# Two conditioned transformer layers: modulated normalization, attention and MLP

A Trainium2 kernel in raw Bass, and a series of changes to it. Each change is traced through the code, then its result is given.

At build time `plan()` simulates the streams of `steps()` on PE, ACT, DVE, Pool and SP, and returns a fixed `ORDER` per engine and a `BANK` out of seven PSUM banks for each PE product except `pv`. Each engine then walks its own `ORDER` list and waits on semaphores such as `bank_full`, `bank_free`, `split`, `parts_ready` and `stacked`. SP loads the weights up front, with `load_rest(1)` issued inside its loop, and passes Q and K through DRAM scratch into stacked bf16 rows in `QS` and `KS`. Large weights are split into high and low parts by `wsplit`, ACT writing the high part and DVE or Pool the low part. Attention runs over 16 groups of four heads, where `pv` accumulates in `OB` and `oT`, `o` and `aT` carry the result to `proj`.

## The inputs

The reference program's inputs, by name, type and shape:

~~~text
x: float32 [2, 512, 144]
cond_1152: float32 [2, 144]
L0_cond_W_qkv: float32 [144, 432]
L0_cond_b_qkv: float32 [432]
L0_cond_W_proj: float32 [144, 144]
L0_cond_b_proj: float32 [144]
L0_cond_W_fc1: float32 [144, 576]
L0_cond_b_fc1: float32 [576]
L0_cond_W_fc2: float32 [576, 144]
L0_cond_b_fc2: float32 [144]
L0_cond_W_ada: float32 [144, 864]
L0_cond_b_ada: float32 [864]
L1_cond_Wq: float32 [144, 144]
L1_cond_Wk: float32 [144, 144]
L1_cond_Wv: float32 [144, 144]
L1_cond_Wp: float32 [144, 144]
L1_cond_bp: float32 [144]
L1_cond_W1: float32 [144, 576]
L1_cond_b1: float32 [576]
L1_cond_W2: float32 [576, 144]
L1_cond_b2: float32 [144]
L1_cond_Wa: float32 [144, 864]
L1_cond_ba: float32 [864]
~~~

## The kernel

This version passes the check below. Parts that the changes do not touch are left out, as marked.

~~~python
import concourse.bass as bass
import concourse.mybir as mybir
from contextlib import ExitStack
F32 = mybir.dt.float32
F32R = mybir.dt.float32r
BF16 = mybir.dt.bfloat16
U32 = mybir.dt.uint32
ALU = mybir.AluOpType
ACT = mybir.ActivationFunctionType
AX = mybir.AxisListType
P = 128
B, T, C = 2, 512, 144
L = 2
H = 16
D = C // H
FF = 4 * C
NT = T // P
R = C - P
NG = 4
HG = H // NG
QK = 2 * C
QKW = [128, 128, QK - 256]
FW = [128, 128, 128, 128, FF - 512]
NF = len(FW)
VW = D + 1
CT = 32
SR = 96
EPS = 1e-6
SCALE = float(D) ** -0.5
NEG = -1e30
GELU_C = 0.7978845608028654
GELU_A = 0.044715
Q_RUNS = [(0, 1, 3), (1, 1, 2), (2, 1, 1)]
K_RUNS = [(0, 3, 1), (0, 2, 1), (0, 1, 1)]
PRODUCTS = 6
MROW = PRODUCTS * D
KROWS = 96
SH, SC, GA = 0, 1, 2
def head_items(l, b):
    return ([("stats", l, b, 0), ("norm", l, b, 0), ("hT", l, b, 0, 1), ("hT", l, b, 0, 0)]
            + [("qk", l, b, c) for c in (2, 0, 1)] + [("v", l, b, i) for i in range(2)])
def tail_items(l, b):
    items = [("aT", l, b, 0), ("aT", l, b, 1), ("proj", l, b, 0), ("proj", l, b, 1),
             ("stats", l, b, 1), ("norm", l, b, 1), ("hT", l, b, 1, 1), ("hT", l, b, 1, 0)]
    for c in range(NF + 2):
        if c < NF:
            items.append(("fc1", l, b, c))
        if c >= 1 and c - 1 < NF:
            items.append(("tanh", l, b, c - 1))
        if c >= 2:
            items.append(("gate", l, b, c - 2))
    return items + [("fc2", l, b, 0), ("fc2", l, b, 1)]
SIDE = ([("acol", 0, 0), ("wsplit", 0, 0)] + head_items(0, 0) + head_items(0, 1)
        + tail_items(0, 0) + head_items(1, 0) + tail_items(0, 1) + head_items(1, 1)
        + tail_items(1, 0) + tail_items(1, 1))
WEIGHTS = ([("acol", 0, 1), ("wsplit", 0, 1), ("wsplit", 1, 0), ("wsplit", 1, 1), ("acol", 1, 0), ("acol", 1, 1)]
           + [("agate", l, b) for l in range(L) for b in range(B)])
GROUPS = L * B * NG
BANKS = 7
def keys_of(l, qt):
    return (qt + 1) * P if l else T
def first_query(l, kt):
    return kt * P if l else 0
def steps():
    out = []
    def add(stream, engine, item, ns, *after):
        out.append((stream, engine, item, ns, after))
    cost = {"acol": (800, 350), "agate": (1150, 370), "v": (1000, 370), "proj": (1150, 370), "fc2": (2900, 370)}
    loaded = {("acol", 0, 0): 5500, ("acol", 0, 1): 10000, ("wsplit", 0, 0): 7500, ("wsplit", 0, 1): 12000,
              ("wsplit", 1, 0): 14000, ("wsplit", 1, 1): 16000, ("acol", 1, 0): 18000, ("agate", 0, 0): 9000,
              ("agate", 1, 0): 18000}
    norm = None
    for item in SIDE + WEIGHTS:
        kind, l, *rest = item
        b = rest[0]
        stream = "side" if item in SIDE else "weights"
        if kind in cost:
            after = {"acol": [], "agate": [],
                     "v": [("DVE", ("hT", l, b, 0, 0))],
                     "proj": [("ACT", ("aT", l, b, 0)), ("ACT", ("aT", l, b, 1)), ("POOL", ("agate", l, b))],
                     "fc2": [("DVE", ("gate", l, b, NF - 1))]}[kind]
            add(stream, "PE", item, cost[kind][0], *after, loaded.get(item, 0))
            add(stream, "DVE", item, cost[kind][1], ("PE", item))
            if kind == "agate":
                add(stream, "POOL", item, 3200, ("DVE", item), 66000)
            if kind == "fc2" and l == L - 1:
                add("side", "SP", item, 500, ("DVE", item))
        elif kind == "wsplit":
            add(stream, "ACT", item, 1700, loaded[item])
            if stream == "side":
                add(stream, "DVE", item, 1100, ("ACT", item))
            else:
                add(stream, "POOL", item, 6500 if b else 3500, ("ACT", item), 25000)
        elif kind == "stats":
            k = rest[1]
            last = ("proj", l, b) if k else ("fc2", l - 1, b)
            add("side", "DVE", item, 1500, *([("DVE", (*last, i)) for i in range(2)] if l or k else []))
            add("side", "POOL", item, 960, ("DVE", item))
        elif kind == "norm":
            after = [("POOL", ("stats", *item[1:]))]
            if norm:
                after += [("PE", ("hT", *norm[1:], r)) for r in range(2)]
            norm = item
            add("side", "DVE", item, 1060, *after)
# ... lines 105 to 130 left out
    for g in range(GROUPS):
# ... lines 132 to 141 left out
        for u in range(HG * NT):
            kt = u // HG
            w = T - first_query(l, kt)
            n = g * NT + kt
            add("attend", "PE", ("scores", g, u), w / 2.4 + 60 * l, ("rows", ("mT", g)))
            add("attend", "ACT", ("scores", g, u), w / 1.2 + 60, ("PE", ("scores", g, u)),
                *([("PE", ("pv", (n - 2) // NT, (n - 2) % NT))] if n >= 2 else []))
            if u % HG == HG - 1:
                add("gather", "PE", ("pv", g, kt), w * 1.7 + 140, ("ACT", ("scores", g, u)),
                    *([("ACT", ("oT", g - 1))] if g and kt == 0 else []))
        add("gather", "ACT", ("oT", g), 480, ("PE", ("pv", g, NT - 1)), *([("PE", ("o", g - 1))] if g else []))
        add("gather", "PE", ("o", g), 450, ("ACT", ("oT", g)))
        add("gather", "DVE", ("o", g), 500, ("PE", ("o", g)))
    return out
READER = {"hT": "ACT", "qk": "DVE", "fc1": "ACT", "aT": "ACT", "mT": "ACT", "scores": "ACT"}
ENGINES = ("PE", "ACT", "DVE", "POOL", "SP")
HOLD = {"attend": 3, "max": 3}
OTHERS, CALM = 2, 5
HANDOVER = 150
WINDOW = 0
def plan():
    queues, cost, after, behind, inf = {}, {}, {}, {}, float("inf")
    for stream, engine, item, ns, follows in steps():
        queue = queues.setdefault((engine, stream), [])
        cost[engine, item], after[engine, item] = ns, follows
        for follow in [*follows, *((engine, last) for last in queue[-1:])]:
            if not isinstance(follow, int):
                behind.setdefault(("POOL", follow[1]) if follow[0] == "rows" else follow, []).append((engine, item))
        queue.append(item)
    urgency = {}
    def chain_from(step):
        stack = [step]
        while stack:
            top = stack[-1]
            open_ones = [x for x in behind.get(top, []) if x not in urgency]
            if open_ones:
                stack.extend(open_ones)
            else:
                urgency[top] = cost[top] + HANDOVER * 0 + max([urgency[x] for x in behind.get(top, [])], default=0)
                stack.pop()
    for step in cost:
        if step not in urgency:
            chain_from(step)
    at = {q: 0 for q in queues}
    free = {engine: 0 for engine in ENGINES}
    done, order = {}, {engine: [] for engine in ENGINES}
    bank, before, holder = {}, {}, [(None, None)] * BANKS
    while any(at[q] < len(items) for q, items in queues.items()):
        best = None
        for engine in ENGINES:
            mine_best = []
            for q in queues:
                stream = q[1]
                if q[0] != engine or at[q] == len(queues[q]):
                    continue
                item = queues[q][at[q]]
                ends = []
                for follow in after[engine, item]:
                    if isinstance(follow, int):
                        ends.append(follow)
                    elif follow[0] == "rows":
                        ends.append(done.get(("POOL", follow[1]), inf) + 2000 + HANDOVER)
                    else:
                        ends.append(done.get(follow, inf) + HANDOVER)
                start = max([free[engine], *ends])
                if start == inf:
                    continue
                k = None
                if engine == "PE" and item[0] != "pv":
                    left = [None if i is None else done.get((READER.get(i[0], "DVE"), i)) for i, _ in holder]
                    holds = [s == stream and i is not None and (t is None or t > start)
                             for (i, s), t in zip(holder, left)]
                    group = stream if stream in HOLD else "other"
                    others = [s not in HOLD and i is not None and (t is None or t > start)
                              for (i, s), t in zip(holder, left)]
                    calm = at["PE", "max"] == 0 or at["PE", "attend"] == len(queues["PE", "attend"])
                    used = sum(others) if group == "other" else sum(holds)
                    if used >= HOLD.get(group, CALM if calm else OTHERS):
                        mine = [t for h, t in zip(others if group == "other" else holds, left) if h and t is not None]
                        if not mine:
                            continue
                        start = max(start, min(mine) + HANDOVER)
                    ready = [(0 if i is None else t, n) for n, ((i, _), t) in enumerate(zip(holder, left))
                             if i is None or t is not None]
                    if not ready:
                        continue
                    t, k = min(ready)
                    start = max(start, t + HANDOVER if holder[k][0] else 0)
                mine_best.append((start, -urgency[engine, item], engine, stream, item, k))
            if mine_best:
                first = min(mine_best)[0]
                chosen = min((c for c in mine_best if c[0] <= first + WINDOW), key=lambda c: c[1])
                if best is None or chosen[0] < best[0]:
                    best = chosen
        start, _, engine, stream, item, k = best
        at[engine, stream] += 1
        free[engine] = done[engine, item] = start + cost[engine, item]
        order[engine].append(item)
        if k is not None:
            bank[item] = k
            if holder[k][0]:
                before[item] = holder[k][0]
            holder[k] = (item, stream)
    return order, bank, before
ORDER, BANK, BEFORE = plan()
def ordinals(kinds):
    return {item: n for n, item in enumerate((item for item in SIDE if item[0] in kinds), 1)}
def two_block_kernel(nc, a, out):
    ctx = ExitStack()
    def sb(name, shape, dt=F32):
        return ctx.enter_context(nc.sbuf_tensor(name, shape, dt))
    def ps(name, shape):
        return ctx.enter_context(nc.psum_tensor(name, shape, F32))
    def sem(name):
        return ctx.enter_context(nc.semaphore(name))
    with ctx:
# ... lines 258 to 280 left out
        X = [sb(f"X{b}", [P, NT, C]) for b in range(B)]
# ... lines 282 to 293 left out
        QS = [sb(f"QS{b}", [P, H, T], BF16) for b in range(B)]
        KS = [sb(f"KS{b}", [P, H, T], BF16) for b in range(B)]
        gates = [[sb(f"gates{l}{b}", [P, 2, C]) for b in range(B)] for l in range(L)]
        V = [sb(f"V{b}", [P, NT, H, VW]) for b in range(B)]
# ... lines 298 to 302 left out
        OT = sb("OT", [P, T])
# ... lines 304 to 308 left out
        U = sb("U", [P, NF, T])
# ... lines 310 to 318 left out
        PB = [ps(f"PB{k}", [P, T]) for k in range(BANKS)]
        OB = ps("OB", [P, T])
        def bank_of(item):
            return PB[BANK[item]][:, :]
        scratch = nc.dram_tensor("qk_parts", [L, B, 2, 3, D, H, T], BF16, kind="Internal").ap()
# ... lines 324 to 368 left out
        STATS = ordinals(("stats",))
        NORM = ordinals(("norm",))
        QKN = ordinals(("qk",))
        GATE = ordinals(("gate",))
        HTN = ordinals(("hT",))
        GELU_U = {i: n for n, i in enumerate((i for i in SIDE if i[0] == "fc1" and i[1] == 0), 1)}
        NSTACK = len(Q_RUNS) + len(K_RUNS)
        def full(eng, item):
            eng.wait_ge(bank_full[BANK[item]], nth[item])
        def released(eng, item):
            eng.wait_ge(bank_free[BANK[item]], nth[item])
        def attended(eng, g, kt):
            eng.wait_ge(pv_done, g * NT + kt + 1)
        def before(l, b):
            return (l, 0) if b else (l - 1, 1)
        def lb(g):
            return g // (B * NG), g // NG % B, g % NG * HG
        def by_part(w):
            v = w.rearrange("p (s h d) -> p s d h", s=2, h=H)
            return v[:, :, 0:D - 1, :], v[:, :, D - 1, :]
        def in_part(w):
            return (w[:, 0:2 * P].rearrange("p (s d h) -> p s d h", s=2, h=H),
                    w[:, 2 * P:QK].rearrange("p (s h) -> p s h", s=2))
        def pieces(l, k):
            n = R + 1
            if k:
                s, r = w_fc1_s[l], raw_r[l][1]
                return [(raw[l][1], w_fc1[l][0][:, :], w_fc1[l][1][:, :]), (r, s[0:n, :], s[64:64 + n, :])]
            s, r = w_qkv_s[l], raw_r[l][0]
            out = [*zip(by_part(raw[l][0]), in_part(w_qk[l][0][:, :]), in_part(w_qk[l][1][:, :]))]
            out += [*zip(by_part(r[:, 0:QK]), in_part(s[0:n, 0:QK]), in_part(s[64:64 + n, 0:QK]))]
            return out + [(r[:, QK:], s[0:n, QK:], s[64:64 + n, QK:])]
        def low_values(eng, l, k, link):
            for n, (whole, high, low) in enumerate(pieces(l, k), 1):
                ins = eng.tensor_tensor(low, whole, high.bitcast(F32), ALU.subtract)
                if n < len(pieces(l, k)):
                    link(ins)
            return ins
        block = ctx.enter_context(nc.Block())
        @block.sync
        def _(sp):
            sp.dma_start(cond[:, 0, :], a["cond_1152"][0:P]).then_inc(cond_in, 16)
            sp.dma_start(cond_r[0:R, 0, :], a["cond_1152"][P:C]).then_inc(cond_in, 16)
            row = lambda v: v.rearrange("(a n) -> a n", a=1)
            ada = [("L0_cond_W_ada", "L0_cond_b_ada"), ("L1_cond_Wa", "L1_cond_ba")]
            qkv = [[("L0_cond_W_qkv", i * C) for i in range(3)], [("L1_cond_Wq", 0), ("L1_cond_Wk", 0), ("L1_cond_Wv", 0)]]
            def load_ada(l, k, n=1):
                w, bias = (a[name] for name in ada[l])
                cols = slice(k * 3 * C, (k + n) * 3 * C)
                sp.dma_start(w_ada[l][:, cols], w[0:P, cols]).then_inc(ada_in[l][k], 16)
                sp.dma_start(w_ada_r[l][0:R, cols], w[P:C, cols]).then_inc(ada_in[l][k], 16)
                sp.dma_start(w_ada_r[l][R:R + 1, cols], row(bias)[:, cols]).then_inc(ada_in[l][k], 16)
            def load_x(b):
                sp.dma_start(X[b][:, :, :], a["x"][b].rearrange("(t p) c -> p t c", p=P)).then_inc(x_in[b], 16)
            load_x(0)
            load_ada(0, 0)
            w = a["L0_cond_W_qkv"]
            sp.dma_start(raw[0][0], w[0:P, 0:QK]).then_inc(qkv_in[0], 16)
            sp.dma_start(raw_r[0][0][0:R], w[P:C, :]).then_inc(qkv_in[0], 16)
            sp.dma_start(raw_r[0][0][R:R + 1], row(a["L0_cond_b_qkv"])).then_inc(qkv_in[0], 16)
            sp.dma_start(w_v[0][:, :], w[0:P, QK:3 * C]).then_inc(qkv_in[0], 16)
            load_ada(0, 1)
            load_x(1)
# ... lines 432 to 435 left out
            def load_fc1(l):
                w1, b1 = (a[n] for n in names[l][2:4])
                sp.dma_start(raw[l][1], w1[0:P, :]).then_inc(fc1_in[l], 16)
                sp.dma_start(raw_r[l][1][0:R], w1[P:C, :]).then_inc(fc1_in[l], 16)
                sp.dma_start(raw_r[l][1][R:R + 1], row(b1)).then_inc(fc1_in[l], 16)
            def load_out(l):
                wp, bp, _, _, w2, b2 = (a[n] for n in names[l])
                sp.dma_start(w_proj[l][:, :], wp[0:P, :]).then_inc(proj_in[l], 16)
                sp.dma_start(w_proj_r[l][0:R], wp[P:C, :]).then_inc(proj_in[l], 16)
                sp.dma_start(w_proj_r[l][R:R + 1], row(bp)).then_inc(proj_in[l], 16)
                sp.dma_start(w_fc2[l][:, 0:4, :], w2[0:4 * P, :].rearrange("(c p) n -> p c n", p=P)).then_inc(proj_in[l], 16)
                sp.dma_start(w_fc2[l][0:FW[4], 4, :], w2[4 * P:FF, :]).then_inc(proj_in[l], 16)
                sp.dma_start(w_fc2[l][FW[4]:FW[4] + 1, 4, :], row(b2)).then_inc(proj_in[l], 16)
            def load_rest(part):
                if part == 0:
                    load_fc1(0)
                    for i, name in enumerate(("L1_cond_Wq", "L1_cond_Wk")):
                        sp.dma_start(raw[1][0][:, i * C:(i + 1) * C], a[name][0:P, :]).then_inc(qkv_in[1], 16)
                    for i, name in enumerate(("L1_cond_Wq", "L1_cond_Wk", "L1_cond_Wv")):
                        sp.dma_start(raw_r[1][0][0:R, i * C:(i + 1) * C], a[name][P:C, :]).then_inc(qkv_in[1], 16)
                    sp.dma_start(w_v[1][:, :], a["L1_cond_Wv"][0:P, :]).then_inc(qkv_in[1], 16)
                    load_fc1(1)
                    load_ada(1, 0, 2)
                else:
                    load_out(0)
                    load_out(1)
            load_rest(0)
            for item in ORDER["SP"]:
                kind, *args = item
                if kind == "qk":
                    l, b, c = args
                    sp.wait_ge(parts_ready, QKN[item])
                    if c == 2:
                        for i in range(2):
                            sp.dma_start(scratch[l, b, i, :, D - 1].rearrange("s h t -> h s t"),
# ... lines 471 to 482 left out
                    if l == 0 and c:
                        sp.dma_start(dst[MROW:MROW + 3, :, :],
                                     onesb[0:3, None, :].to_broadcast([3, H, T])).then_inc(stacked[b][0], 16)
                    for i, (h0, h1) in enumerate(((0, HG), (HG, H))):
                        done = stacked[l * B + b][i]
                        row0 = 0
                        for first, n, times in runs:
# ... lines 490 to 492 left out
                            rows = D * n * times
                            sp.dma_start(dst[row0:row0 + rows, h0:h1, :], src).then_inc(done, 16)
                            row0 += rows
                        if l and c == 0:
                            sp.dma_start(dst[MROW:MROW + 3, h0:h1, :],
                                         zerosb[0:3, None, :].to_broadcast([3, h1 - h0, T])).then_inc(done, 16)
                    if (l, b, c) == (0, 0, 1):
                        load_rest(1)
# ... lines 501 to 507 left out
        def _(pool):
            chain = [0]
            def link(ins):
                chain[0] += 1
                ins.then_inc(pool_step, 1)
                pool.wait_ge(pool_step, chain[0])
# ... lines 514 to 533 left out
            def gate_weights(l, b):
                released(pool, ("agate", l, b))
                pool.wait_ge(proj_in[l], 16 * 6)
                pool.wait_ge(gw_filled, 1)
                g = gates[l][b]
                nc.gpsimd.tensor_tensor(g_proj[l][b][:, :], w_proj[l][:, :], g[:, 0, :], ALU.mult)
                nc.gpsimd.tensor_tensor(g_proj_r[l][b][0:R + 1, :], w_proj_r[l][:, :], g[0:R + 1, 0, :], ALU.mult)
                for c in range(NF):
                    w = FW[c] + (c == NF - 1)
                    last = nc.gpsimd.tensor_tensor(g_fc2[l][b][0:w, c, :], w_fc2[l][0:w, c, :], g[0:w, 1, :], ALU.mult)
                last.then_inc(gated, 1)
            for item in ORDER["POOL"]:
                kind, *args = item
# ... lines 547 to 566 left out
                elif kind == "wsplit":
                    l, k = args
                    pool.wait_ge(high_w, 2 * l + k + 1)
                    low_values(nc.gpsimd, l, k, link).then_inc(low_w[2 * l + k], 1)
                    pool.wait_ge(low_w[2 * l + k], 1)
                elif kind == "agate":
# ... lines 573 to 590 left out
        def _(act):
            act.wait_ge(silu_ready, 1)
            nc.scalar.activation(cond[:, 2, :], cond[:, 1, :], ACT.Tanh)
            nc.scalar.activation(cond_r[0:R, 2, :], cond_r[0:R, 1, :], ACT.Tanh).then_inc(th_ready, 1)
            for item in ORDER["ACT"]:
                kind, *args = item
                if kind == "wsplit":
                    l, k = args
                    act.wait_ge(fc1_in[l] if k else qkv_in[l], 48 if k else (96 if l else 64))
                    act.wait_ge(filled if l or k else filled_first, 1)
                    for whole, high, low in pieces(l, k):
                        nc.scalar.activation(high, whole, ACT.Copy)
# ... lines 603 to 641 left out
                elif kind == "oT":
# ... lines 643 to 646 left out
                    if g == 0:
                        act.wait_ge(low_w[2], 1)
                    nc.scalar.activation(OT[:, :], OB[:, :], ACT.Copy).then_inc(o_ready, 1)
                elif kind == "aT":
                    l, b, r = args
                    full(act, item)
                    if (l, b, r) == (0, 0, 1):
                        act.wait_ge(outputs_filled, 1)
                    dst, n = (aT_r[0:R, :], R) if r else (aT[:, :], P)
                    nc.scalar.activation(dst, bank_of(item)[0:n, :], ACT.Copy).then_inc(bank_free[BANK[item]], 1)
# ... lines 657 to 670 left out
                elif kind == "tanh":
                    l, b, c = args
                    act.wait_ge(u_ready, GELU_U[("fc1", l, b, c)])
                    w = FW[c]
                    nc.scalar.activation(U[0:w, c, :], U[0:w, c, :], ACT.Tanh).then_inc(t_ready, 1)
        @block.vector
        def _(dve):
            chain = [0]
            def link(ins):
                chain[0] += 1
                ins.then_inc(dve_step, 1)
                dve.wait_ge(dve_step, chain[0])
            nc.vector.memset(cond_r[:, 3, :], 1.0)
            nc.vector.memset(w_qkv_s[0][:, :].bitcast(F32), 0.0).then_inc(filled_first, 1)
            dve.wait_ge(cond_in, 32)
            nc.vector.tensor_scalar(cond[:, 1, :], cond[:, 0, :], 0.5, None, ALU.mult)
            nc.vector.tensor_scalar(cond_r[0:R, 1, :], cond_r[0:R, 0, :], 0.5, None, ALU.mult).then_inc(silu_ready, 1)
            nc.vector.memset(hT_s[0:32, :].bitcast(F32), 1.0)
            nc.vector.memset(hT_s[32:64, :].bitcast(F32), 0.0)
            nc.vector.memset(hT_s[64:SR, :].bitcast(F32), 1.0)
            dve.wait_ge(th_ready, 1)
            dve.wait_ge(silu_ready, 1)
            nc.vector.scalar_tensor_tensor(cond[:, 3, :], cond[:, 2, :], 1.0, cond[:, 1, :], ALU.add, ALU.mult)
            nc.vector.scalar_tensor_tensor(cond_r[0:R, 3, :], cond_r[0:R, 2, :], 1.0, cond_r[0:R, 1, :],
                                           ALU.add, ALU.mult).then_inc(silu_ready, 1)
            dve.wait_ge(silu_ready, 2)
            for b in range(B):
                nc.vector.tensor_copy(cond_w[:, b, :], cond[:, 3, b:b + 1].to_broadcast([P, P]))
                ins = nc.vector.tensor_copy(cond_wr[:, b, :], cond_r[:, 3, b:b + 1].to_broadcast([R + 1, P]))
            ins.then_inc(wide_ready, 1)
            for b in range(B):
                nc.vector.memset(V[b][:, :, :, D:VW], 1.0)
            nc.vector.memset(OB[:, :], 0.0)
            nc.vector.memset(aT_r[:, :], 1.0).then_inc(outputs_filled, 1)
            last_norm = None
            for item in ORDER["DVE"]:
                kind, *args = item
                bank = bank_of(item) if item in BANK else None
                if kind == "wsplit":
                    dve.wait_ge(high_w, 1)
                    low_values(nc.vector, 0, 0, lambda ins: None).then_inc(low_w[0], 1)
                elif kind == "acol":
                    l, k = args
                    full(dve, item)
                    for dst, n, at0 in ((mod[l], P, 0), (mod_r[l], R, 2 * B)):
                        nc.vector.tensor_copy(dst[:, k, SH, :], bank[0:n, at0:at0 + B])
                        ins = nc.vector.tensor_scalar(dst[:, k, SC, :], bank[0:n, at0 + B:at0 + 2 * B], 1.0, None, ALU.add)
                    ins.then_inc(bank_free[BANK[item]], 1)
                elif kind == "agate":
# ... lines 720 to 723 left out
                elif kind == "stats":
                    l, b, k = args
                    if (l, k) == (0, 0):
                        dve.wait_ge(x_in[b], 16)
                    else:
                        for i in range(2):
# ... lines 730 to 735 left out
                    link(ins)
                    nc.vector.tensor_scalar(veps[:, :], mean[:, :, 1], EPS, None, ALU.add).then_inc(stats_ready, 1)
                elif kind == "norm":
                    l, b, k = args
                    dve.wait_ge(rstd_ready, STATS[("stats", l, b, k)])
                    dve.wait_ge(stats_ready, STATS[("stats", l, b, k)])
                    if last_norm:
                        for r in range(2):
                            full(dve, ("hT", *last_norm[1:], r))
                    last_norm = item
                    for t in range(NT):
                        ins = nc.vector.tensor_scalar(hn[:, t, :], X[b][:, t, :], mean[:, t, 0:1],
                                                      rstd[:, t:t + 1], ALU.subtract, ALU.mult)
                    ins.then_inc(normed, 1)
                elif kind == "hT":
                    l, b, k, r = args
                    released(dve, item)
                    if r:
                        nc.vector.tensor_copy(hT_s[64:64 + R, :], hT_r[:, :])
                        link(nc.vector.tensor_copy(hT_s[0:R, :], hT_r[:, :]))
                        nc.vector.tensor_tensor(hT_s[32:32 + R, :], hT_r[:, :], hT_s[0:R, :].bitcast(F32),
                                                ALU.subtract).then_inc(split, 1)
                    else:
                        link(nc.vector.tensor_copy(hT_p[0][:, :], hT[:, :]))
                        nc.vector.tensor_tensor(hT_p[1][:, :], hT[:, :], hT_p[0][:, :].bitcast(F32),
                                                ALU.subtract).then_inc(split, 1)
                elif kind == "qk":
                    l, b, c = args
                    w = QKW[c]
                    dve.wait_ge(high_ready, QKN[item])
                    if QKN[item] > 1:
                        dve.wait_ge(parts_ready, QKN[item] - 1)
                    hi, mid, lo = (parts[0:w, c, i, :] for i in range(3))
                    nc.vector.tensor_tensor(rest[0:w, :], bank[0:w, :], hi, ALU.subtract).then_inc(bank_free[BANK[item]], 1)
# ... lines 770 to 780 left out
                elif kind == "max":
# ... lines 782 to 784 left out
                    if g >= 2 and u == 0:
                        dve.wait_ge(msplit_ready, g - 1)
                    nc.vector.tensor_reduce(negm[:, g % 2, qt, j:j + 1], bank[:, 0:keys_of(g // (B * NG), qt)],
                                            AX.X, ALU.max, negate=True).then_inc(bank_free[BANK[item]], 1)
                elif kind == "o":
                    g, = args
                    l, b, h = lb(g)
                    full(dve, item)
                    if l == 0 and g % NG == 0:
                        for i in ((1,) if b else (0, 2)):
                            dve.wait_ge(low_w[i], 1)
                    if l and g % NG == 0:
                        full(dve, ("aT", l - 1, b, 1))
                    o = bank[:, :].rearrange("p (t j c) -> p t j c", t=NT, j=HG)
                    link(nc.vector.reciprocal(rden[:, :, :], o[:, :, :, D]))
                    nc.vector.tensor_tensor(at[b][:, :, h * D:(h + HG) * D].rearrange("p t (j d) -> p t j d", j=HG),
                                            o[:, :, :, 0:D], rden[:, :, :, None].to_broadcast([P, NT, HG, D]),
                                            ALU.mult).then_inc(bank_free[BANK[item]], 1)
                elif kind in ("proj", "fc2"):
                    l, b, i = args
                    full(dve, item)
                    x = X[b][:, 2 * i:2 * i + 2, :]
                    ins = nc.vector.tensor_tensor(x, x, bank[:, 0:2 * C].rearrange("p (t c) -> p t c", t=2), ALU.add)
                    ins.then_inc(bank_free[BANK[item]], 1)
                elif kind == "fc1":
                    l, b, c = args
                    w = FW[c]
                    released(dve, item)
                    u = U[0:w, c, :]
                    link(nc.vector.tensor_scalar(u, u, 8 * GELU_C * GELU_A, 2 * GELU_C, ALU.mult, ALU.add))
                    nc.vector.tensor_tensor(u, u, xh[0:w, c, :], ALU.mult).then_inc(u_ready, 1)
                elif kind == "gate":
                    l, b, c = args
                    w = FW[c]
                    if l == 0:
                        dve.wait_ge(t_ready, GELU_U[("fc1", l, b, c)])
                    released(dve, ("fc1", l, b, c))
                    u = U[0:w, c, :]
                    nc.vector.scalar_tensor_tensor(u, u, 1.0, xh[0:w, c, :], ALU.add, ALU.mult).then_inc(g_ready, 1)
        @block.tensor
        def _(pe):
            pe.wait_ge(consts, 2)
            def wide_product(bank, w, w_s, c0, n):
                cols = slice(c0, c0 + n)
                nc.tensor.matmul(bank[0:n, :], w[0][:, cols], hT_p[0][:, :], start=True, stop=False)
                nc.tensor.matmul(bank[0:n, :], w[0][:, cols], hT_p[1][:, :], start=False, stop=False)
                nc.tensor.matmul(bank[0:n, :], w[1][:, cols], hT_p[0][:, :], start=False, stop=False)
                return nc.tensor.matmul(bank[0:n, :], w_s[:, cols], hT_s[:, :], start=False, stop=True)
            for item in ORDER["PE"]:
# ... lines 834 to 838 left out
                if kind == "acol":
                    l, k = args
                    pe.wait_ge(silu_ready, 2)
                    pe.wait_ge(ada_in[l][0 if l else k], 48)
                    for r, n in enumerate((P, R)):
                        for s in range(2):
# ... lines 845 to 849 left out
                elif kind == "agate":
                    l, b = args
                    pe.wait_ge(wide_ready, 1)
                    for k in range(2):
                        pe.wait_ge(ada_in[l][0 if l else k], 48)
                        c0 = (3 * k + GA) * C
                        o = bank[:, k * C:(k + 1) * C]
# ... lines 857 to 859 left out
                elif kind == "hT":
                    l, b, k, r = args
                    pe.wait_ge(normed, NORM[("norm", l, b, k)])
                    for t in range(NT):
                        src = hn[:, t, P:C] if r else hn[:, t, 0:P]
# ... lines 865 to 867 left out
                elif kind == "qk":
                    l, b, c = args
                    pe.wait_ge(split, HTN[("hT", l, b, 0, 0)])
                    pe.wait_ge(low_w[2 * l], 1)
                    wide_product(bank, w_qk[l], w_qkv_s[l], c * P, QKW[c]).then_inc(filled_bank, 1)
                elif kind == "v":
                    l, b, i = args
                    for t in range(2):
                        tok = slice((2 * i + t) * P, (2 * i + t + 1) * P)
                        o = bank[:, t * C:(t + 1) * C]
                        nc.tensor.matmul(o, hT[:, tok], w_v[l][:, :], start=True, stop=False)
                        ins = nc.tensor.matmul(o, hT_s[:, tok], w_qkv_s[l][:, QK:3 * C], start=False, stop=True)
                    ins.then_inc(filled_bank, 1)
                elif kind == "max":
                    g, u = args
                    l, b, h = lb(g)
                    j, qt = divmod(u, NT)
                    if u == 0 and g % NG < 2:
                        pe.wait_ge(stacked[g // NG][g % NG], 16 * (NSTACK + (l or g % NG == 0)))
                    w = keys_of(l, qt)
                    o = bank
                    q = QS[b][0:KROWS, h + j, qt * P:(qt + 1) * P]
                    ins = nc.tensor.matmul(o[:, 0:w], q, KS[b][0:KROWS, h + j, 0:w], start=True, stop=(l == 0))
                    if l:
                        ins = nc.tensor.matmul(o[:, w - P:w], identb[:, :], mask_qk[:, :], start=False, stop=True)
                    ins.then_inc(filled_bank, 1)
                elif kind == "mT":
                    g, = args
                    pe.wait_ge(msplit_ready, g + 1)
                    for t in range(NT):
                        ins = nc.tensor.transpose(bank.bitcast(BF16)[0:3 * HG, t * P:(t + 1) * P],
                                                  msp[:, t, :, :].rearrange("p s j -> p (s j)"), identb[:, :])
                    ins.then_inc(filled_bank, 1)
                elif kind == "scores":
# ... lines 902 to 904 left out
                    if u == 0:
                        pe.wait_ge(m_in[g % 2], 16 * (g // 2 + 1))
                    q0 = first_query(l, kt)
                    ins = nc.tensor.matmul(bank[:, q0:T], KS[b][0:KROWS, h + j, kt * P:(kt + 1) * P],
# ... lines 909 to 912 left out
                elif kind == "pv":
# ... lines 914 to 916 left out
                    if kt == 0 and g:
                        pe.wait_ge(o_ready, g)
                    if g == 0 and kt == 0:
                        pe.wait_ge(outputs_filled, 1)
                    if kt == 0 and g % NG == 0:
                        for i in range(2):
# ... lines 923 to 928 left out
                elif kind == "o":
                    g, = args
                    pe.wait_ge(o_ready, g + 1)
                    for t in range(NT):
                        ins = nc.tensor.transpose(bank[:, t * P:(t + 1) * P], OT[:, t * P:(t + 1) * P], ident[:, :])
# ... lines 934 to 942 left out
                elif kind == "proj":
                    l, b, i = args
                    pe.wait_ge(gated, l * B + b + 1)
                    for r in range(2):
                        released(pe, ("aT", l, b, r))
# ... lines 948 to 953 left out
                elif kind == "fc1":
                    l, b, c = args
                    pe.wait_ge(split, HTN[("hT", l, b, 1, 0)])
                    pe.wait_ge(low_w[2 * l + 1], 1)
                    wide_product(bank, w_fc1[l], w_fc1_s[l], c * P, FW[c]).then_inc(filled_bank, 1)
                elif kind == "fc2":
                    l, b, i = args
                    pe.wait_ge(g_ready, GATE[("gate", l, b, NF - 1)])
                    pe.wait_ge(filled_late, 1)
                    for t in range(2):
                        tok = slice((2 * i + t) * P, (2 * i + t + 1) * P)
# ... lines 965 to 969 left out
def kernel(**inputs):
# ... lines 971 to 975 left out
    for name, value in inputs.items():
        v = np.ascontiguousarray(np.asarray(value).T if name == "cond_1152" else value)
        arrays["in_" + name] = v
        aps[name] = nc.dram_tensor("in_" + name, v.shape, mybir.dt.from_np(v.dtype), kind="ExternalInput").ap()
    out = nc.dram_tensor("out", (B, T, C), F32, kind="ExternalOutput").ap()
# ... lines 981 to 984 left out
~~~

## The check

Each version is built for the chip and then run in the instruction-level simulator with its race detector on. The run must end, and the outputs must be finite and agree with the reference within bounds. A version can fail by a data race (a PSUM bank conflict among them), a semaphore race, a deadlock, NaN or inf, wrong values, a read of memory that it has not written, or a refusal by the build. The simulator fills memory that was never written with NaN and refuses most reads of bytes that still belong to an earlier tile.

## Change 1, to the kernel above

~~~diff
--- before.py
+++ after.py
@@ -693,15 +693,16 @@
             nc.vector.scalar_tensor_tensor(cond[:, 3, :], cond[:, 2, :], 1.0, cond[:, 1, :], ALU.add, ALU.mult)
             nc.vector.scalar_tensor_tensor(cond_r[0:R, 3, :], cond_r[0:R, 2, :], 1.0, cond_r[0:R, 1, :],
                                            ALU.add, ALU.mult).then_inc(silu_ready, 1)
-            dve.wait_ge(silu_ready, 2)
-            for b in range(B):
-                nc.vector.tensor_copy(cond_w[:, b, :], cond[:, 3, b:b + 1].to_broadcast([P, P]))
-                ins = nc.vector.tensor_copy(cond_wr[:, b, :], cond_r[:, 3, b:b + 1].to_broadcast([R + 1, P]))
-            ins.then_inc(wide_ready, 1)
-            for b in range(B):
-                nc.vector.memset(V[b][:, :, :, D:VW], 1.0)
-            nc.vector.memset(OB[:, :], 0.0)
-            nc.vector.memset(aT_r[:, :], 1.0).then_inc(outputs_filled, 1)
+            def fill_late():
+                dve.wait_ge(silu_ready, 2)
+                for b in range(B):
+                    nc.vector.tensor_copy(cond_w[:, b, :], cond[:, 3, b:b + 1].to_broadcast([P, P]))
+                    ins = nc.vector.tensor_copy(cond_wr[:, b, :], cond_r[:, 3, b:b + 1].to_broadcast([R + 1, P]))
+                ins.then_inc(wide_ready, 1)
+                for b in range(B):
+                    nc.vector.memset(V[b][:, :, :, D:VW], 1.0)
+                nc.vector.memset(OB[:, :], 0.0)
+                nc.vector.memset(aT_r[:, :], 1.0).then_inc(outputs_filled, 1)
             last_norm = None
             for item in ORDER["DVE"]:
                 kind, *args = item
@@ -747,6 +748,8 @@
                         ins = nc.vector.tensor_scalar(hn[:, t, :], X[b][:, t, :], mean[:, t, 0:1],
                                                       rstd[:, t:t + 1], ALU.subtract, ALU.mult)
                     ins.then_inc(normed, 1)
+                    if NORM[item] == 1:
+                        fill_late()
                 elif kind == "hT":
                     l, b, k, r = args
                     released(dve, item)
~~~

The change wraps the DVE's filling of `cond_w`, `cond_wr`, the ones column of `V`, `OB` and `aT_r` in `fill_late()`, called after the first `norm`. Two things are to be checked: whether no DVE step up to that `norm` depends on a PE step at or behind the wait on `wide_ready`, and whether every first use of `V`, `OB` and `aT_r` is ordered after `outputs_filled` or its own fill.

On `plan()`'s clock DVE's steps up to the first `norm` (13210 to 14270) are both layer 0 `acol` steps, `wsplit` and `stats`. The `acol` steps need PE work booked at 5500 and 10000, which waits for `silu_ready` 2, still raised ahead of the loop. `wsplit` needs ACT, `stats` needs `x_in`, and `norm` needs Pool's `rstd_ready`. `pe.wait_ge(wide_ready, 1)` stands in `agate`, whose first step is queued in the weights stream behind `("acol", 1, 0)` at 18000. Both needed PE steps therefore precede it, and DVE reaches `fill_late()` without it.

`NORM[item] == 1` holds for one item, so the fill runs once, and its wait for `silu_ready` 2 is already met. The ones column of `V` and the zeroed `OB` are first used by `pv`, where PE waits for `outputs_filled` at `g == 0 and kt == 0`; later `pv` steps follow on the same queue. DVE's `v` step comes after `hT`, thus after the fill. ACT waits for `outputs_filled` before `("aT", 0, 0, 1)` writes `aT_r`. The increment still sits on the last `memset`, so every first use stays ordered.

Verdict: it passes the check.

Result: the version passed the check.

## Change 2, to the kernel above

~~~diff
--- before.py
+++ after.py
@@ -811,8 +811,7 @@
                     w = FW[c]
                     released(dve, item)
                     u = U[0:w, c, :]
-                    link(nc.vector.tensor_scalar(u, u, 8 * GELU_C * GELU_A, 2 * GELU_C, ALU.mult, ALU.add))
-                    nc.vector.tensor_tensor(u, u, xh[0:w, c, :], ALU.mult).then_inc(u_ready, 1)
+                    nc.vector.scalar_tensor_tensor(u, u, 2 * GELU_C, xh[0:w, c, :], ALU.add, ALU.mult).then_inc(u_ready, 1)
                 elif kind == "gate":
                     l, b, c = args
                     w = FW[c]
@@ -883,7 +882,7 @@
                     l, b, h = lb(g)
                     j, qt = divmod(u, NT)
                     if u == 0 and g % NG < 2:
-                        pe.wait_ge(stacked[g // NG][g % NG], 16 * (NSTACK + (l or g % NG == 0)))
+                        pe.wait_ge(stacked[g // NG][g % NG], 16 * (NSTACK + (g % NG == 0)))
                     w = keys_of(l, qt)
                     o = bank
                     q = QS[b][0:KROWS, h + j, qt * P:(qt + 1) * P]
~~~

The change fuses the two DVE instructions of `fc1` into one `scalar_tensor_tensor` without the multiplication by `8 * GELU_C * GELU_A`, and changes the count awaited on `stacked` in `max`. Two things are to be checked: whether `U` already carries that factor when ACT hands it over, and whether the awaited count covers every DMA that increments `stacked[g // NG][g % NG]` in both layers.

The passing code multiplies `u` by `8 * GELU_C * GELU_A`, about 0.285, adds `2 * GELU_C` and multiplies by `xh`; so it takes `U` from ACT without that factor. The diff touches no ACT line. The fused form gives the `u` term weight 1 in the tanh argument, a fault of values, seen only when outputs are compared after the run.

On `stacked`, SP issues three `Q_RUNS` and three `K_RUNS` DMAs per half, so `NSTACK` is 6. In layer 0 `if l == 0 and c:` adds one to `stacked[b][0]` only: 7 and 6. In layer 1 `if l and c == 0:` lies inside the loop over halves: 7 and 7. The new count is 7 for `g % NG == 0` and 6 otherwise.

At `g` = 9 PE thus waits for 96 on `stacked[2][1]`, which seven DMAs raise to 112. The Trainium skill's page "DMA: Bandwidth & Descriptors" says later DMAs' completions can fill a shared count, so the wait can pass while one transfer into `QS` or `KS` is still in flight. This semaphore race is met during the run, before any comparison.

Verdict: it fails with a semaphore race.

Result: the version failed with a semaphore race.

~~~text
SemaphoreRace: PE (I-3923) waits for semaphore $160 stacked21 >= 96, which can be met by SP (I-156) (incremented it to 16), SP (I-157) (incremented it to 32), SP (I-158) (incremented it to 48), SP (I-159) (incremented it to 64), SP (I-167) (incremented it to 80), SP (I-168) (incremented it to 96) and also by SP (I-157) (incremented it to 32), SP (I-158) (incremented it to 48), SP (I-159) (incremented it to 64), SP (I-167) (incremented it to 80), SP (I-168) (incremented it to 96), SP (I-169) (incremented it to 112): on hardware the wait may pass after either.
~~~

## Change 3, to the kernel above

~~~diff
--- before.py
+++ after.py
@@ -453,7 +453,6 @@
                         sp.dma_start(raw[1][0][:, i * C:(i + 1) * C], a[name][0:P, :]).then_inc(qkv_in[1], 16)
                     for i, name in enumerate(("L1_cond_Wq", "L1_cond_Wk", "L1_cond_Wv")):
                         sp.dma_start(raw_r[1][0][0:R, i * C:(i + 1) * C], a[name][P:C, :]).then_inc(qkv_in[1], 16)
-                    sp.dma_start(w_v[1][:, :], a["L1_cond_Wv"][0:P, :]).then_inc(qkv_in[1], 16)
                     load_fc1(1)
                     load_ada(1, 0, 2)
                 else:
~~~

The change removes from `load_rest` the DMA that loads `L1_cond_Wv` into `w_v[1]` and increments `qkv_in[1]`. Two things are to be checked: whether the remaining DMAs bring `qkv_in[1]` to the 96 that ACT awaits in `wsplit` for layer 1, and whether `w_v[1]` is written with its weights before the layer 1 `v` matmuls read it.

In the kernel above six DMAs of `load_rest(0)` raise `qkv_in[1]`: two into `raw[1][0]`, three into `raw_r[1][0]`, one into `w_v[1]`. That is 96, exactly what `96 if l else 64` asks. Five remain, which gives 80, and SP has issued them all before its loop. ACT therefore cannot leave `("wsplit", 1, 0)`. `plan()` books that step at 14000, while the first `norm` occupies DVE from 13210 to 14270 and the `hT` transposes read its `hn`, so ACT's first `hT` lies behind the wait.

That `hT` bank is never released. DVE stands at `released(dve, item)` in `hT`, the second `stats` behind it leaves Pool waiting for `stats_ready`, and PE's `qk` lacks `split`. None of these can raise `qkv_in[1]`, so the engines stop for good.

The removed line also brought the first 128 rows of `L1_cond_Wv` into `w_v[1]`, which layer 1's `v` matmuls multiply by. This second fault is not reached: layer 1's `qk` precedes `v` on PE and waits for `low_w[2]`, which Pool raises only after `high_w` reaches 3.

Verdict: it deadlocks.

Result: the version deadlocked.

~~~text
DeadlockException: Deadlock detected!
simulate(): machine quiescent with 23 timeline(s) still parked — deadlock:
  core 0 I-1641: parked on SemWait { wait: SyncWait { sync_type: semaphore, id: 147, ant_name: Some("bank_free2"), wait_mode: sem_ge_imm, wait_value: Some(1), wait_reg: None }, receive_overhead_ns: 7 }
  core 0 I-1642: parked on DeviceAcquire { device: Engine { engine: DVE, component: WAIT_STAGE }, role: OTHER, parts: DeviceParts { mask: 65535, mode: 0 } }
  core 0 I-1644: parked on DeviceAcquire { device: Engine { engine: DVE, component: WAIT_STAGE }, role: OTHER, parts: DeviceParts { mask: 65535, mode: 0 } }
  core 0 I-1646: parked on DeviceAcquire { device: Engine { engine: DVE, component: WAIT_STAGE }, role: OTHER, parts: DeviceParts { mask: 65535, mode: 0 } }
[cut]
~~~
